# A change to a kernel

A Trainium2 kernel in raw Bass. Each change is traced through the code before it is run; then its result is given, and at the end why.

## The inputs

The reference program's inputs, by name, type and shape:

~~~text
L0_attn_x: float32 [16, 256, 128]
L0_attn_w_norm: float32 [128]
L0_attn_W_in: float32 [128, 384]
L0_attn_lambda_log: float32 [128]
L0_attn_W_out: float32 [128, 128]
L0_ffn_weight: float32 [128, 128]
L0_ffn_disha: float32 [64, 128]
L1_attn_time_mix_k: float32 [128]
L1_attn_time_mix_v: float32 [128]
L1_attn_time_mix_r: float32 [128]
L1_attn_time_decay: float32 [128]
L1_attn_time_first: float32 [128]
L1_attn_Wk: float32 [128, 128]
L1_attn_Wv: float32 [128, 128]
L1_attn_Wr: float32 [128, 128]
L1_attn_Wo: float32 [128, 128]
L1_attn_ln_w: float32 [128]
L1_attn_ln_b: float32 [128]
L1_ffn_ln1_w: float32 [128]
L1_ffn_ln1_b: float32 [128]
L1_ffn_ln2_w: float32 [128]
L1_ffn_ln2_b: float32 [128]
L1_ffn_conv_w: float32 [128, 1, 3]
L1_ffn_attn_w: float32 [128, 384]
L1_ffn_proj_w: float32 [128, 128]
L1_ffn_router_w: float32 [128, 4]
L1_ffn_expert_wv: float32 [4, 128, 1024]
L1_ffn_expert_proj: float32 [4, 512, 128]
~~~

## The kernel

This version passes the check below. Parts that the changes do not touch are left out, as marked.

~~~python
from contextlib import ExitStack
import concourse.bass as bass
from concourse import mybir
F32 = mybir.dt.float32
BF16 = mybir.dt.bfloat16
I32 = mybir.dt.int32
U32 = mybir.dt.uint32
ALU = mybir.AluOpType
ACT = mybir.ActivationFunctionType
AX_X = mybir.AxisListType.X
ds = bass.ds
P = 128
B, T, C = 16, 256, 128
TOK = B * T
NT = TOK // P
CH = 512
NCH = TOK // CH
TPC = CH // P
SPC = CH // T
H, D = 16, 8
E, FF = 4, 512
FB = FF // P
GROUPS_G = 2
GT = NT // GROUPS_G
GB = GT + E - 1
NB = GROUPS_G * GB
LN_EPS, RMS_EPS = 1e-5, 1e-6
SCALE = float(D) ** -0.5
Q_PART = (0, 0, 0, 1, 1, 2)
K_PART = (0, 1, 2, 0, 1, 0)
MAX_ROW = 96
LANES = 4
PARAMS = ["w_norm", "lambda_log", "mix_k", "mix_v", "mix_r", "decay", "first", "ln_w", "ln_b",
          "ln1_w", "ln1_b", "ln2_w", "ln2_b", "conv0", "conv1", "conv2"]
GROUPS = ((0, 0, 4), (0, 4, 4), (1, 0, 8), (0, 8, 4), (0, 12, 4), (1, 8, 8))
NG = len(GROUPS)
NS = 12
class Signal:
    def __init__(self, sem, per=1):
        self.sem, self.per = sem, per
    def start(self, eng):
        eng.sem_inc(self.sem, 2 * self.per)
    def done(self, c, n=None):
        return (c + 2) * self.per + (self.per if n is None else n)
    def freed(self, c):
        return (c + 1) * self.per
class Fixed:
    def __init__(self, sem):
        self.sem = sem
class Lanes:
    def __init__(self, sems, per):
        self.sems, self.per = sems, per
# ... lines 53 to 55 left out
    def wait_done(self, eng, u, turn):
        eng.wait_ge(self.sems[u], (turn + 2) * self.per)
    def wait_freed(self, eng, u, turn):
        eng.wait_ge(self.sems[u], (turn + 1) * self.per)
def run_steps(eng, n, step, lag, period=2):
    lo = (lag + period - 1) // period * period
    hi = lo + (n - lo) // period * period
    def fixed(s):
        step(s, lambda l: (s - l, (s - l) % period, (s - l) // period), lambda l: 0 <= s - l < n)
    for s in range(lo):
        fixed(s)
    if hi > lo:
        with eng.Fori(0, (hi - lo) // period) as i:
            for w in range(lo, lo + period):
                step(i * period + w,
                     lambda l: (i * period + (w - l), (w - l) % period, i + (w - l) // period),
                     lambda l: True)
    for s in range(hi, n + lag):
        fixed(s)
START = {"A": 0, "B": NCH + 1, "C": 2 * NCH + 1, "D": 3 * NCH + 1, "F": 0, "G": NCH // GROUPS_G + 2}
def dense(parts):
    for s in range(START["D"] + NCH + 4):
        for stage, lag, part in parts:
            c = s - START[stage] - lag
            if 0 <= c < NCH:
                part(c, c % 2, c // 2)
def in_turn(eng, n, parts, period=2):
    def step(s, at, live):
        for lag, part in parts:
            if live(lag):
                part(*at(lag))
    run_steps(eng, n, step, max(lag for lag, _ in parts), period)
def model_kernel(nc, x_in, params_in, w_in, w_out, w_ffn, disha2, w_kvr, w_o, w_qk, w_v, w_proj,
# ... lines 89 to 94 left out
    with ExitStack() as ctx:
# ... lines 96 to 99 left out
        def signal(name, per=1):
            return Signal(sem(name), per)
        X = sb("X", [P, NT, C])
        XRES = sb("XRES", [P, NT, C])
        Y = sb("Y", [P, NT, C])
        V = sb("V", [P, NT, C])
        XA = V
        bn = sb("bn", [P, NT, 6])
        mean, var, half = (sb(k, [P, NT]) for k in ("mean", "var", "half"))
        tv, rsq, nt = (sb(k, [P, 2, NT]) for k in ("tv", "rsq", "nt"))
        r1, rs = rsq[:, 0, :], rsq[:, 1, :]
        rp1, mr = (sb(k, [P, NT]) for k in ("rp1", "mr"))
# ... lines 112 to 117 left out
        W_o = sb("W_o", [P, C])
# ... lines 119 to 121 left out
        W_router = sb("W_router", [P, E])
        ident = sb("ident", [P, P])
        ident_b = sb("ident_b", [P, P], BF16)
        rope = sb("rope", [P, 2, T])
        masks = sb("masks", [P, 2, P])
        masks_b = sb("masks_b", [P, 2, 4, P], BF16)
# ... lines 128 to 132 left out
        ones = sb("ones", [P, T])
# ... lines 134 to 145 left out
        QS = stack_q[:].bitcast(BF16).rearrange("p (l h t) -> p l h t", l=LANES, h=H)
# ... lines 147 to 149 left out
        KS = stack_k[:].bitcast(BF16).rearrange("p (l h t) -> p l h t", l=LANES, h=H)
        Vx = sb("Vx", [P, 2, 2, H, 32])
        Pt = mix[:].rearrange("p u n t -> p (u n t)")[:, 0:2048].rearrange("p (u n) -> p u n", u=2)
        M = sb("M", [P, 2, 2, H])
# ... lines 154 to 157 left out
        HN = Y
# ... lines 159 to 172 left out
        xTg, sg, glu, gT = ta, tr, gv, ga
        before = sb("before", [P, P])
        before_b, ones_b = (sb(k, [P, P], BF16) for k in ("before_b", "ones_b"))
# ... lines 176 to 185 left out
        ps = ctx.enter_context(nc.psum_tensor("ps", [P, 8, 512], F32))
        def par(name):
            k = PARAMS.index(name)
            return params[:, k:k + 1]
        ld_x = [sem(f"ld_x{c}") for c in range(NCH)]
        ld_w = sem("ld_w")
        N_W, N_W2 = 6, 11
        ld_w2 = sem("ld_w2")
        ld_e = sem("ld_e")
        prep = sem("prep")
        prep_act = sem("prep_act")
        prep_pool = sem("prep_pool")
        N_POOL = 7
# ... lines 199 to 205 stand in the diff
        s_mmA = signal("s_mmA", 3)
        s_actA = signal("s_actA", 5)
        s_rv = signal("s_rv")
        s_uu = signal("s_uu")
        s_y = signal("s_y")
        s_dif = signal("s_dif")
        s_mix = signal("s_mix", 3)
        s_mmC = signal("s_mmC", 3)
        s_sig = signal("s_sig")
        s_kvC = signal("s_kvC", 4)
        s_conv = signal("s_conv", 3)
        s_mmD = signal("s_mmD", 5)
        s_rot = signal("s_rot", 4)
        s_full = signal("s_full", 2)
        s_hi = signal("s_hi", 4)
        s_lo = signal("s_lo", 4)
        s_v = signal("s_v")
        s_st = Lanes([sem(f"s_st{u}") for u in range(2)], 32)
        s_ldst = Lanes([sem(f"s_ldst{u}") for u in range(LANES)], 16 * 12)
        s_mrow = Lanes([sem(f"s_mrow{u}") for u in range(LANES)], 32)
        s_use = signal("s_use")
        s_S = signal("s_S", NS)
        s_max = signal("s_max", NS)
        s_mT = signal("s_mT")
        s_mp = signal("s_mp", 2)
        s_ST = signal("s_ST", NG)
        s_exp = signal("s_exp", NG)
        s_pv = signal("s_pv", NG)
        s_yr = signal("s_yr", 2)
        s_yT = signal("s_yT", 2)
        s_rden = signal("s_rden", 2)
        s_yn = signal("s_yn", 2)
        s_vx = signal("s_vx")
        s_sum = signal("s_sum")
        zeroed = sem("zeroed")
        s_turnG, s_xTG, s_rt, s_lg = (signal(k) for k in ("s_turnG", "s_xTG", "s_rt", "s_lg"))
# ... lines 242 to 247 left out
        s_bT, s_hT, s_up, s_silu, s_glu, s_gT, s_gTc, s_dn, s_yc = (
            signal(k) for k in ("s_bT", "s_hT", "s_up", "s_silu", "s_glu", "s_gT", "s_gTc", "s_dn", "s_yc"))
        s_fin = sem("s_fin")
        stored = sem("stored")
        XS0 = {k: NCH * n for n, k in enumerate("ABCDG")}
        TR0 = {k: NCH * n for n, k in enumerate("ABCDF")}
        RES0 = {k: NCH * n for n, k in enumerate("ACF")}
# ... lines 255 to 263 left out
        def _(sp):
            for s in (s_st, s_ldst, s_mrow, s_hs, s_yo):
                s.start(sp)
            for c in range(NCH):
                sp.dma_start(X[:, c * TPC:(c + 1) * TPC, :], x_tiles[:, c * TPC:(c + 1) * TPC, :])\
                  .then_inc(ld_x[c], 16)
            def store_parts(c, u, turn):
                for n in range(2):
# ... lines 272 to 301 stand in the diff
            def block_rows(tensors, k):
                return tensors[k // GB][k % GB * P:(k % GB + 1) * P, :]
            for s in range(NB + 4):
                if s < NB:
                    u = s % LANES
                    if s % GB == 0:
                        sp.wait_ge(scattered[s // GB], 16 * GT)
# ... lines 309 to 314 left out
            for c in range(NCH):
                sp.wait_ge(s_fin, c + 1)
                sp.dma_start(out_tiles[:, c * TPC:(c + 1) * TPC, :], XRES[:, c * TPC:(c + 1) * TPC, :])\
                  .then_inc(stored, 16)
            sp.wait_ge(stored, 16 * NCH)
        @block.gpsimd
        def _(pool):
            for s in (s_rv, s_dif, s_vx, s_full, s_sum, s_res):
# ... lines 323 to 332 stand in the diff
                pool.tensor_tensor(rv[:, u, :], tr[:, u, :], gv[:, u, :], ALU.mult).then_inc(s_rv.sem, 1)
            def shift(c, u, turn):
                pool.wait_ge(s_xT.sem, s_xT.done(TR0["C"] + c))
                pool.wait_ge(s_mix.sem, s_mix.freed(c))
                pool.tensor_tensor(dif[:, u, :].rearrange("p (s t) -> p s t", s=SPC), hp[:, u, :, 2:T + 2],
                                   hp[:, u, :, 1:T + 1], ALU.subtract).then_inc(s_dif.sem, 1)
            def rotate(c, u, turn):
                for n in range(2):
                    pool.wait_ge(s_rot.sem, s_rot.done(c, 2 * n + 2))
                    pool.wait_ge(s_lo.sem, s_lo.done(c - 1, n + 1))
                    pool.tensor_tensor(full[:, n, :], rot[:, n, 0, :], rot[:, n, 1, :], ALU.add)\
                        .then_inc(s_full.sem, 1)
# ... lines 345 to 361 stand in the diff
                    ins = pool.tensor_copy(
                        Vx[:, u % 2, kb, :, 0:D],
                        V[:, ds(b * 2 + kb, 1), :].rearrange("p o (h d) -> p (o h) d", h=H))
                ins.then_inc(s_vx.sem, 1)
            pool.wait_ge(s_v.sem, s_v.done(NCH - 1))
            in_turn(pool, B, [(0, spread_values)])
            def add_streams(c, u, turn):
                pool.wait_ge(s_new.sem, s_new.done(NEW0["F"] + c))
                pool.tensor_tensor(XRES[:, ds(c * TPC, TPC), :], X[:, ds(c * TPC, TPC), :],
                                   XA[:, ds(c * TPC, TPC), :], ALU.add).then_inc(s_sum.sem, 1)
            dense([("F", 2, add_streams)])
            for g in range(GROUPS_G):
                if g == 0:
                    pool.wait_ge(zeroed, 16 * GROUPS_G)
                pool.wait_ge(route_v, ROUTED[g])
                for t in range(g * GT, (g + 1) * GT):
                    pool.indirect_dma_start(
                        out=sorted_in[g], out_offset=bass.IndirectOffsetOnAxis(ap=pos[:, t:t + 1], axis=0),
                        in_=HN[:, t, :], in_offset=None).then_inc(scattered[g], 16)
            pool.wait_ge(s_sum.sem, s_sum.done(NCH - 1))
            for g in range(GROUPS_G):
                for u in range(2):
                    k = (g + 1) * GB
                    pool.wait_ge(s_yo.sems[u], 16 * (1 + (k + 1 - u) // 2))
                for t in range(g * GT, (g + 1) * GT):
                    pool.indirect_dma_start(
                        out=X[:, t, :], out_offset=None, in_=sorted_out[g],
                        in_offset=bass.IndirectOffsetOnAxis(ap=pos[:, t:t + 1], axis=0))\
# ... lines 390 to 396 stand in the diff
                    (W_ffn[:], w_ffn), (DISHA[:], disha2), (W_kvr[:], w_kvr), (W_o[:], w_o),
                    (W_qk[:], w_qk), (W_v[:], w_v), (W_proj[:], w_proj), (W_router[:], w_router),
                    (rope[:], rope_in), (masks[:], mask_in), (pick[:], pick_in),
                    (before[:], before_in), (block_at[:], block_in))):
                act.dma_start(dst, src).then_inc(ld_w if n < N_W else ld_w2, 16)
            act.wait_ge(ld_w, 16 * N_W)
# ... lines 403 to 408 stand in the diff
                    for sig, value in users:
                        act.wait_ge(sig.sem, value(c))
                    nc.scalar.copy(xT[:, u, :], ps[:, 0, :]).then_inc(s_xT.sem, 1)
                return part
            def scale_turned(stage, dst, w, b, users):
                def part(c, u, turn):
                    act.wait_ge(s_tr.sem, s_tr.done(TR0[stage] + c))
                    for sig, value in users:
                        act.wait_ge(sig.sem, value(c))
                    src, to = ps[:, 0, :], dst[:, u]
                    if dst is hp:
                        src, to = src.rearrange("p (s t) -> p s t", s=SPC), hp[:, u, :, 2:T + 2]
                    nc.scalar.activation(to, src, ACT.Identity, bias=par(b), scale=par(w)).then_inc(s_xT.sem, 1)
                return part
            def act_a(c, u, turn):
# ... lines 424 to 431 left out
            out_b = lambda c: s_out.freed(NEW0["B"] + c)
            def act_c(c, u, turn):
                act.wait_ge(s_mmC.sem, s_mmC.done(c, 3))
                act.wait_ge(s_kvC.sem, s_kvC.freed(c))
                nc.scalar.activation(rg[:, u, :], ps[:, 1 + 3 * u + 2, :], ACT.Sigmoid).then_inc(s_sig.sem, 1)
            pads = [(Fixed(prep_pool), lambda c: 2)]
            def split(c, u, turn):
                s_st.wait_freed(act, u, turn)
                for n in range(2):
                    act.wait_ge(s_full.sem, s_full.done(c, n + 1))
                    nc.scalar.copy(kq[:, u, n, 0, :], full[:, n, :]).then_inc(s_hi.sem, 1)
# ... lines 443 to 463 stand in the diff
                    nc.scalar.activation(Pt[:, g % 2, :].rearrange("p (k n) -> p k n", k=2),
                                         ps[:, 2 + 2 * (g % 2):4 + 2 * (g % 2), :], ACT.Exp,
                                         scale=SCALE).then_inc(s_exp.sem, 1)
                    if g in (3, 5):
                        half = 0 if g == 3 else 1
# ... lines 469 to 475 stand in the diff
                act.wait_ge(s_rt.sem, s_rt.freed(c))
                nc.scalar.activation(xTg[:, u, :], ps[:, 1, :], ACT.Identity, bias=par("ln2_b"),
                                     scale=par("ln2_w")).then_inc(s_xTG.sem, 1)
            def take_logits(c, u, turn):
                act.wait_ge(s_rt.sem, s_rt.done(c))
                nc.scalar.copy(logits[:, c * TPC:(c + 1) * TPC, :],
                               ps[:, 2 + u, 0:TPC * E].rearrange("p (t e) -> p t e", t=TPC)).then_inc(s_lg.sem, 1)
            dense([("F", 0, copy_turned("F", [(s_out, out_f)])), ("G", 0, scale_g), ("G", 1, take_logits)])
            def block_in_(k, u, turn):
                act.wait_ge(s_bT.sem, s_bT.done(k))
                act.wait_ge(s_up.sem, s_up.freed(k))
                nc.scalar.activation(hT[:, u, :], ps[:, 0, 0:P], ACT.Identity, bias=par("ln2_b"),
                                     scale=par("ln2_w")).then_inc(s_hT.sem, 1)
            def block_silu(k, u, turn):
                act.wait_ge(s_up.sem, s_up.done(k))
                act.wait_ge(s_glu.sem, s_glu.freed(k))
                nc.scalar.activation(sg[:, u, :], ps[:, 1 + u, :], ACT.Silu).then_inc(s_silu.sem, 1)
# ... lines 493 to 498 left out
        def _(dve):
# ... lines 500 to 513 left out
            def factors(stage, part):
# ... lines 515 to 528 left out
                if n == 2:
                    made.append(dve.tensor_scalar(tv[:, 1, t], var[:, t], 1.0 + eps2, LN_EPS * eps2,
                                                  ALU.mult, ALU.add))
                link(*made)
                link(dve.tensor_scalar(r.bitcast(I32), v.bitcast(I32), -0.5, float(0x5F3759DF), ALU.mult, ALU.add))
                for _ in range(3):
# ... lines 535 to 543 stand in the diff
                    if stage != "G":
                        dve.wait_ge(s_tr.sem, s_tr.freed(TR0[stage] + c))
                    for j in range(TPC):
                        x = source[stage][:, tiles(c, j), :].rearrange("p o c -> p (o c)")
                        to = HN[:, c * TPC + j, :] if stage == "G" else xs[:, u, j, :]
                        ins = dve.tensor_scalar(to, x, mean[:, tiles(c, j)],
                                                f[:, tiles(c, j)], ALU.subtract, ALU.mult)
                    ins.then_inc(s_xs.sem, 1)
                return part
            def add_product(stage):
                k0 = NEW0[stage]
                to = XA if stage == "F" else X
                def part(c, u, turn):
                    dve.wait_ge(s_out.sem, s_out.done(k0 + c))
# ... lines 558 to 563 stand in the diff
                    take_stats(to, c)
                    if (c + 1) % (NCH // 2) == 0:
                        factors({"A": "B", "B": "C", "C": "D", "F": "G"}[stage], c // (NCH // 2))
                return part
            for c in range(NCH):
                dve.wait_ge(ld_x[c], 16)
                take_stats(X, c)
                if (c + 1) % (NCH // 2) == 0:
                    factors("A", c // (NCH // 2))
            dve.wait_ge(ld_w, 16 * N_W)
            dve.wait_ge(prep_act, 3)
            dve.wait_ge(prep_pool, 1)
            dve.tensor_scalar(W_in[:], W_in[:], par("w_norm"), None, ALU.mult).then_inc(prep, 1)
            dve.tensor_scalar(lam[:, 1:2], lam[:, 0:1], -0.5, -0.5, ALU.mult, ALU.add).then_inc(prep, 1)
            dve.tensor_scalar(dec[:, 1:2], dec[:, 0:1], 0.5, 0.5, ALU.mult, ALU.add).then_inc(prep, 1)
            dve.wait_ge(prep, 3)
            dve.tensor_scalar(W_out[:], W_out[:], lam[:, 1:2], None, ALU.mult).then_inc(prep, 1)
            dve.tensor_scalar(decay_row[:], ones[:], dec[:, 1:2], None, ALU.mult).then_inc(prep, 1)
            dve.tensor_tensor(W_ffn[:], W_ffn[:], DISHA[:], ALU.add).then_inc(prep, 1)
            dve.tensor_copy(ident_b[:], ident[:]).then_inc(prep, 1)
            def recur(c, u, turn):
# ... lines 585 to 589 left out
                dve.wait_ge(s_out.sem, s_out.freed(NEW0["A"] + c))
# ... lines 591 to 616 left out
                dve.wait_ge(s_out.sem, s_out.freed(NEW0["C"] + c))
                dve.tensor_tensor(y[:, u, :], sk[:, u, :], rg[:, u, :], ALU.mult).then_inc(s_kvC.sem, 1)
            def convolve(c, u, turn):
                dve.wait_ge(s_xT.sem, s_xT.done(TR0["D"] + c))
# ... lines 621 to 636 left out
            def remainder(n):
                def part(c, u, turn):
                    dve.wait_ge(s_hi.sem, s_hi.done(c, n + 1))
                    dve.tensor_tensor(rem[:, n, :], full[:, n, :], kq[:, u, n, 0, :], ALU.subtract)\
                        .then_inc(s_lo.sem, 1)
                return part
            def low_parts(c, u, turn):
                s_st.wait_freed(dve, u, turn)
                for n in range(2):
                    dve.wait_ge(s_hi.sem, s_hi.done(c, n + 3))
                    dve.tensor_tensor(kq[:, u, n, 2, :], rem[:, n, :], kq[:, u, n, 1, :], ALU.subtract)\
# ... lines 648 to 661 stand in the diff
                    dve.wait_ge(s_mT.sem, s_mT.freed(b))
                if n < 4:
                    to, src = M[:, u, 0, 4 * n:4 * n + 4], ps[:, n % 2, :].rearrange("p (h k) -> p h k", h=4)
                else:
                    h = 2 * (n - 4)
                    to, src = M[:, u, 1, h:h + 2], ps[:, n % 2, :].rearrange("p (h k) -> p h k", h=2)
                dve.tensor_reduce(to, src, AX_X, ALU.max).then_inc(s_max.sem, 1)
            def normalise(b, half):
                u = half
                dve.wait_ge(s_yT.sem, s_yT.done(b, half + 1))
                o = ps[:, 7, :].rearrange("p (g q j c) -> p g q j c", g=2, q=2, j=4)
                dve.reciprocal(rden[:, u], o[:, :, :, :, D]).then_inc(s_rden.sem, 1)
                dve.wait_ge(s_rden.sem, s_rden.done(b, half + 1))
                for q in range(2):
                    to = Y[:, ds(b * 2 + q, 1), half * 64:half * 64 + 64]
                    ins = dve.tensor_tensor(
                        to.rearrange("p o (g j d) -> p (o g) j d", g=2, j=4), o[:, :, q, :, 0:D],
                        rden[:, u, :, q, :].rearrange("p g (j d) -> p g j d", d=1).to_broadcast([P, 2, 4, D]),
                        ALU.mult)
                ins.then_inc(s_yn.sem, 1)
            def minus_max(b, u, turn):
                dve.wait_ge(s_mT.sem, s_mT.done(b))
                s_mrow.wait_freed(dve, u, turn)
                dve.tensor_scalar(mp[:, u, 0, :], ps[0:H, 7, 0:T], -1.0, None, ALU.mult).then_inc(s_mp.sem, 1)
                dve.wait_ge(s_mp.sem, s_mp.done(b, 1))
                dve.scalar_tensor_tensor(out=mp[:, u, 1, :], in0=ps[0:H, 7, 0:T], scalar=-1.0,
                                         in1=mp[:, u, 0, :], op0=ALU.mult, op1=ALU.subtract)\
                    .then_inc(s_mp.sem, 1)
            def attend(s, at, live):
                for n in range(NS):
# ... lines 692 to 704 stand in the diff
                g = c // (NCH // GROUPS_G)
                t = slice(g * GT, (g + 1) * GT)
                k = slice(g * GB, (g + 1) * GB)
                wide = lambda a: a.rearrange("p (t e) -> p t e", e=1).to_broadcast([P, GT, E])
                over = lambda a: a.rearrange("p (t e) -> p t e", t=1).to_broadcast([P, GT, E])
# ... lines 710 to 740 left out
                link(dve.tensor_scalar(expf[:, k], block_at[:], starts[:, 1:2], None, ALU.is_ge))
                for e in range(2, E):
                    link(dve.scalar_tensor_tensor(out=expf[:, k], in0=block_at[:], scalar=starts[:, e:e + 1],
                                                  in1=expf[:, k], op0=ALU.is_ge, op1=ALU.add))
                link(dve.tensor_scalar(exp_i[:, k], expf[:, k], float(FF), None, ALU.mult))
            routes = [0]
            dense([("F", 2, add_product("F")), ("G", 0, scale_inputs("G")), ("G", 2, route)])
            def block_glu(k, u, turn):
                dve.wait_ge(s_silu.sem, s_silu.done(k))
                dve.wait_ge(s_gT.sem, s_gT.freed(k))
                dve.tensor_tensor(glu[:, u, :], sg[:, u, :], ps[:, 3 + u, :], ALU.mult).then_inc(s_glu.sem, 1)
            def block_out(k, u, turn):
                dve.wait_ge(s_dn.sem, s_dn.done(k))
# ... lines 754 to 763 left out
        def _(pe):
# ... lines 765 to 767 left out
            def turn(stage):
                def part(c, u, turn_):
                    pe.wait_ge(s_xT.sem, s_xT.done(TR0[stage] + c - 1))
                    if stage == "F":
                        pe.wait_ge(s_yn.sem, s_yn.done(B - 1))
                    else:
                        pe.wait_ge(s_xs.sem, s_xs.done(XS0[stage] + c))
                    for j in range(TPC):
                        src = Y[:, c * TPC + j, :] if stage == "F" else xs[:, u, j, :]
                        ins = pe.transpose(ps[:, 0, j * P:(j + 1) * P], src, ident[:])
                    ins.then_inc(s_tr.sem, 1)
                return part
            def product(stage, a, w, ready):
                k0 = NEW0[stage]
                def part(c, u, turn_):
                    ready(c)
                    pe.wait_ge(s_new.sem, s_new.freed(k0 + c) if stage in "BF" and c > 0 else s_new.done(k0 + c - 1))
                    for j in range(TPC):
                        ins = pe.matmul(ps[:, out_bank(stage, u), j * C:(j + 1) * C], a[:, u, j * P:(j + 1) * P], w[:],
                                        start=(j == 0), stop=True, skip_group_check=True)
                    ins.then_inc(s_out.sem, 1)
                return part
# ... lines 790 to 792 left out
                pe.wait_ge(s_xT.sem, s_xT.done(TR0["A"] + c))
# ... lines 794 to 801 left out
                    pe.wait_ge(s_new.sem, s_new.done(NEW0["B"] + NCH - 1))
# ... lines 803 to 806 left out
            def project_d(c, u, turn_):
# ... lines 808 to 815 left out
                for j in range(TPC):
                    ins = pe.matmul(ps[:, 5, j * C:(j + 1) * C], hc[:, u, j * P:(j + 1) * P], W_v[:],
                                    start=(j == 0), stop=True, skip_group_check=True)
                ins.then_inc(s_mmD.sem, 1)
            def weights_there(c, u, turn_):
                if c == 0:
                    pe.wait_ge(ld_w2, 16 * N_W2)
            dense([("A", 3, product("A", y, W_out, lambda c: pe.wait_ge(s_y.sem, s_y.done(c)))),
# ... lines 824 to 832 stand in the diff
                if n < 4:
                    pe.matmul(bank, ident_b[:], masks_b[:, 0].rearrange("p k c -> p (k c)"), start=True, stop=False,
                              skip_group_check=True)
                    for k in range(4):
                        ins = pe.matmul(bank[:, k * P:(k + 1) * P], QS[0:MAX_ROW, lane, 4 * n + k, 0:P],
                                        KS[0:MAX_ROW, lane, 4 * n + k, 0:P], start=False, stop=True,
                                        skip_group_check=True)
                else:
# ... lines 841 to 843 left out
                    for k in range(2):
                        ins = pe.matmul(bank[:, k * T:(k + 1) * T], QS[0:MAX_ROW, lane, h + k, P:T],
# ... lines 846 to 865 left out
            def weigh(b, u, g):
                kb, h0, nh = GROUPS[g]
                pe.wait_ge(s_exp.sem, s_exp.done(b, g + 1))
                if g in (0, 3):
                    pe.wait_ge(s_yr.sem, s_yr.done(b, g // 3))
                w = T - kb * P
                for k in range(nh):
                    h = h0 + k
                    j, q = h % 4, h // 4 % 2
                    ins = pe.matmul(ps[32 * j:32 * j + 32, 6, q * T + kb * P:(q + 1) * T], Vx[:, u, kb, h, :],
                                    Pt[:, g % 2, k * w:(k + 1) * w], start=(g % 3 == 0), stop=(kb == 1),
                                    skip_group_check=True)
                ins.then_inc(s_pv.sem, 1)
            def turn_outputs(b, half):
                pe.wait_ge(s_yn.sem, s_yn.done(b, half))
                pe.wait_ge(s_yr.sem, s_yr.done(b, half + 1))
# ... lines 882 to 921 stand in the diff
                for j in range(TPC):
                    ins = pe.transpose(ps[:, 1, j * P:(j + 1) * P], HN[:, c * TPC + j, :], ident[:])
                ins.then_inc(s_turnG.sem, 1)
            def logits_g(c, u, turn_):
                pe.wait_ge(s_xTG.sem, s_xTG.done(c))
                pe.wait_ge(s_lg.sem, s_lg.freed(c))
                for j in range(TPC):
                    ins = pe.matmul(ps[:, 2 + u, j * E:(j + 1) * E], xTg[:, u, j * P:(j + 1) * P], W_router[:],
                                    start=(j == 0), stop=True, skip_group_check=True)
                ins.then_inc(s_rt.sem, 1)
            def count_g(c, u, turn_):
                if (c + 1) % (NCH // GROUPS_G):
                    return
                g = c // (NCH // GROUPS_G)
                pe.wait_ge(route_v, ONE_HOT[g])
                o = oh_b[:, g * GT:(g + 1) * GT, :].rearrange("p t e -> p (t e)")
                pe.matmul(ps[:, 4, 0:GT * E], before_b[:], o, start=True, stop=True)
                pe.matmul(ps[:, 5, 0:GT * E], ones_b[:], o, start=True, stop=True).then_inc(s_cnt, 1)
            dense([("F", 1, product("F", xT, W_proj, lambda c: pe.wait_ge(s_xT.sem, s_xT.done(TR0["F"] + c)))),
                   ("F", 0, turn("F")), ("G", 2, count_g), ("G", 1, logits_g), ("G", 0, turn_g)])
            pe.wait_ge(ld_e, 32)
            pe.wait_ge(route_v, ROUTED[-1] + E)
            def block_turn(k, u, turn_):
                s_hs.wait_done(pe, u, turn_)
                pe.wait_ge(s_hT.sem, s_hT.done(k - 1))
                pe.transpose(ps[:, 0, 0:P], hs[:, u, :], ident[:]).then_inc(s_bT.sem, 1)
            def block_up(k, u, turn_, e):
                pe.wait_ge(s_hT.sem, s_hT.done(k))
                pe.wait_ge(s_glu.sem, s_glu.freed(k))
                for n in range(2):
                    ins = pe.matmul(ps[:, 1 + 2 * n + u % 2, :], hT[:, u % 2, :], W_up[:, ds(e * 2 + n * FF, FF)],
# ... lines 953 to 980 left out
def kernel(**inputs):
# ... lines 982 to 986 left out
    F = "L1_ffn_"
# ... lines 988 to 999 left out
    before = (q < k).astype(np.float32)
# ... lines 1001 to 1012 left out
        "before": before, "block": np.tile(np.arange(GB, dtype=np.float32) * P, (P, 1)),
# ... lines 1014 to 1016 left out
    for name, a in arrays.items():
        a = np.ascontiguousarray(a)
        data[f"in_{name}"] = a
        args.append(nc.dram_tensor(f"in_{name}", a.shape, mybir.dt.from_np(a.dtype), kind="ExternalInput").ap())
# ... lines 1021 to 1024 left out
~~~

## The check

Each version is built for the chip and then run in the instruction-level simulator with its race detector on. The run must end, and the outputs must be finite and agree with the reference within bounds. A version can fail by a data race, a semaphore race, a deadlock, NaN or inf, wrong values, a read of memory that it has not written, or a refusal by the build. The simulator fills memory that was never written with NaN and refuses most reads of bytes that still belong to an earlier tile.

## Change 1, to the kernel above

~~~diff
--- before.py
+++ after.py
@@ -199,7 +199,7 @@
         stat_v = sem("stat_v")
         s_xs = signal("s_xs")
         s_new = signal("s_new")
-        s_res = signal("s_res")
+        s_res, s_res2 = signal("s_res"), signal("s_res2")
         s_tr = signal("s_tr")
         s_xT = signal("s_xT")
         s_out = signal("s_out")
@@ -272,30 +272,40 @@
                     sp.wait_ge(s_lo.sem, s_lo.done(c, n + 3))
                     sp.dma_start(qk_dram[n, :, :, ds(c * CH, CH)].rearrange("a p t -> p a t"),
                                  kq[:, u, n, :, :]).then_inc(s_st.sems[u], 16)
-            sp.wait_ge(prep_pool, 4)
+            sp.wait_ge(prep_pool, 3)
             for g in range(GROUPS_G):
                 sp.dma_start(sorted_in[g].rearrange("(p n) c -> p (n c)", p=P), stack_q[:, 0:GB * C])\
                   .then_inc(zeroed, 16)
-            dense([("D", 2, store_parts)])
             def load_stack(b, u, turn):
-                sp.wait_ge(s_ST.sem, s_ST.per * (b - LANES + 3) if not isinstance(b, int) else
-                           max(s_ST.per * (b - LANES + 3), 1))
+                if not isinstance(b, int) or b >= LANES:
+                    sp.wait_ge(s_ST.sem, s_ST.done(b - LANES))
                 for n, (dst, split) in enumerate(((QS, Q_PART), (KS, K_PART))):
                     for k, part in enumerate(split):
                         sp.dma_start(
                             dst[D * k:D * (k + 1), u, :, :],
                             qk_dram[n, part, :, ds(b * T, T)].rearrange("(h d) t -> d h t", d=D),
                         ).then_inc(s_ldst.sems[u], 16)
+            def first_stacks(c, u, turn):
+                if c * SPC >= LANES:
+                    return
+                if c == 0:
+                    sp.wait_ge(prep_pool, N_POOL)
+                    sp.wait_ge(zeroed, 16 * GROUPS_G)
+                s_st.wait_done(sp, u, turn)
+                for b in range(c * SPC, (c + 1) * SPC):
+                    load_stack(b, b % LANES, b // LANES)
+            def other_stacks(b, u, turn):
+                if not isinstance(b, int) or b >= LANES:
+                    load_stack(b, u, turn)
             def max_rows(b, u, turn):
                 sp.wait_ge(s_mp.sem, s_mp.done(b))
                 for r in range(2):
                     sp.dma_start(QS[MAX_ROW + r:MAX_ROW + r + 1, u, :, :], mp[:, u, r, :])\
                       .then_inc(s_mrow.sems[u], 16)
+            dense([("D", 3, store_parts), ("D", 4, first_stacks)])
             for u in range(2):
                 s_st.wait_done(sp, u, NCH // 2 - 1)
-            sp.wait_ge(prep_pool, N_POOL)
-            sp.wait_ge(zeroed, 16 * GROUPS_G)
-            in_turn(sp, B, [(0, load_stack), (2, max_rows)], LANES)
+            in_turn(sp, B, [(0, other_stacks), (2, max_rows)], LANES)
             sp.wait_ge(s_ST.sem, s_ST.done(B - 1))
             sp.dma_start(W_up, w_up).then_inc(ld_e, 16)
             sp.dma_start(W_down, w_down).then_inc(ld_e, 16)
@@ -323,10 +333,15 @@
                 s.start(pool)
             fills = ((ones[:], 1.0), (hp[:], 0.0), (stack_q[:], 0.0), (stack_k[:], 0.0), (Vx[:], 0.0),
                      (KS[MAX_ROW:MAX_ROW + 2, :, :, :], 1.0), (Vx[:, :, :, :, D:D + 1], 1.0))
-            for n, (to, value) in enumerate(fills):
+            def fill(n):
                 if n:
                     pool.wait_ge(prep_pool, n)
-                pool.memset(to, value).then_inc(prep_pool, 1)
+                pool.memset(fills[n][0], fills[n][1]).then_inc(prep_pool, 1)
+            fill(0)
+            fill(1)
+            def fill_stacks(c, u, turn):
+                if c + 2 < len(fills):
+                    fill(c + 2)
             def gates(c, u, turn):
                 pool.wait_ge(s_actA.sem, s_actA.done(c, 5))
                 pool.wait_ge(s_uu.sem, s_uu.freed(c))
@@ -345,17 +360,14 @@
             def keep(stage):
                 def part(c, u, turn):
                     pool.wait_ge(s_xs.sem, s_xs.done(XS0[stage] + c))
-                    for n in range(c * TPC, (c + 1) * TPC):
-                        if stage == "D":
-                            ins = pool.tensor_scalar(XRES[:, n, :], X[:, n, :], mean[:, n:n + 1], r1[:, n:n + 1],
-                                                     ALU.subtract, ALU.mult)
-                        else:
-                            ins = pool.tensor_scalar(XRES[:, n, :], X[:, n, :], rp1[:, n:n + 1], mr[:, n:n + 1],
-                                                     ALU.mult, ALU.subtract)
+                    f = r1 if stage == "D" else rp1
+                    for n in range(c * TPC, c * TPC + TPC // 2):
+                        ins = pool.tensor_scalar(XRES[:, n, :], X[:, n, :], f[:, n:n + 1], mr[:, n:n + 1],
+                                                 ALU.mult, ALU.add)
                     ins.then_inc(s_res.sem, 1)
                 return part
-            dense([("A", 1, gates), ("A", 0, keep("A")), ("C", 0, keep("C")), ("C", 0, shift),
-                   ("D", 2, rotate), ("D", 0, keep("D"))])
+            dense([("A", 1, gates), ("A", 0, keep("A")), ("B", 0, fill_stacks), ("C", 1, shift), ("C", 0, keep("C")),
+                   ("D", 3, rotate), ("D", 0, keep("D"))])
             def spread_values(b, u, turn):
                 pool.wait_ge(s_pv.sem, s_pv.freed(b))
                 for kb in range(2):
@@ -390,7 +402,7 @@
                         .then_inc(gathered[t // TPC], 16)
         @block.scalar
         def _(act):
-            for s in (s_xT, s_actA, s_sig, s_hi, s_v, s_exp, s_yr, s_xTG, s_lg, s_hT, s_silu, s_gTc):
+            for s in (s_res2, s_xT, s_actA, s_sig, s_hi, s_v, s_exp, s_yr, s_xTG, s_lg, s_hT, s_silu, s_gTc):
                 s.start(act)
             for n, (dst, src) in enumerate((
                     (params[:], params_in), (W_in[:], w_in), (ident[:], ident_in), (W_out[:], w_out),
@@ -403,6 +415,14 @@
             nc.scalar.activation(first[:], par("first"), ACT.Exp).then_inc(prep_act, 1)
             nc.scalar.activation(lam[:, 0:1], par("lambda_log"), ACT.Tanh, scale=0.5).then_inc(prep_act, 1)
             nc.scalar.activation(dec[:, 0:1], par("decay"), ACT.Tanh, scale=0.5).then_inc(prep_act, 1)
+            def constants(c, u, turn):
+                copies = [(masks_b[:, :, k, :], masks[:]) for k in range(4)]
+                copies += [(before_b[:], before[:]), (ones_b[:], ones[:, 0:P])]
+                if c == 0:
+                    act.wait_ge(ld_w2, 16 * N_W2)
+                    act.wait_ge(prep_pool, 1)
+                if c < len(copies):
+                    nc.scalar.copy(*copies[c]).then_inc(prep_act, 1)
             def copy_turned(stage, users):
                 def part(c, u, turn):
                     act.wait_ge(s_tr.sem, s_tr.done(TR0[stage] + c))
@@ -443,21 +463,31 @@
                 for n in range(2):
                     act.wait_ge(s_lo.sem, s_lo.done(c, n + 1))
                     nc.scalar.copy(kq[:, u, n, 1, :], rem[:, n, :]).then_inc(s_hi.sem, 1)
+            def keep(stage):
+                def part(c, u, turn):
+                    act.wait_ge(s_xs.sem, s_xs.done(XS0[stage] + c))
+                    f = r1 if stage == "D" else rp1
+                    for n in range(c * TPC + TPC // 2, (c + 1) * TPC):
+                        ins = nc.scalar.activation(XRES[:, n, :], X[:, n, :], ACT.Identity, bias=mr[:, n:n + 1],
+                                                   scale=f[:, n:n + 1])
+                    ins.then_inc(s_res2.sem, 1)
+                return part
             def copy_values(c, u, turn):
                 act.wait_ge(s_mmD.sem, s_mmD.done(c, 5))
                 nc.scalar.copy(V[:, ds(c * TPC, TPC), :], ps[:, 5, :].rearrange("p (t c) -> p t c", t=TPC))\
                     .then_inc(s_v.sem, 1)
-            dense([("A", 1, act_a), ("A", 0, copy_turned("A", [(s_mmA, s_mmA.freed)])),
-                   ("B", 0, copy_turned("B", [(s_out, out_b)])),
-                   ("C", 1, act_c),
+            dense([("A", 1, act_a), ("A", 0, copy_turned("A", [(s_mmA, s_mmA.freed)])), ("A", 0, keep("A")),
+                   ("B", 0, copy_turned("B", [(s_out, out_b)])), ("B", 0, constants), ("C", 2, act_c),
                    ("C", 0, scale_turned("C", hp, "ln_w", "ln_b", pads + [(s_mix, s_mix.freed)])),
-                   ("D", 2, split), ("D", 1, copy_values),
+                   ("C", 0, keep("C")),
+                   ("D", 3, split), ("D", 2, copy_values),
                    ("D", 0, scale_turned("D", hp, "ln1_w", "ln1_b",
-                                         [(s_conv, s_conv.freed), (Fixed(s_mix.sem), lambda c: s_mix.done(NCH - 1))]))])
+                                         [(s_conv, s_conv.freed), (Fixed(s_mix.sem), lambda c: s_mix.done(NCH - 1))])),
+                   ("D", 0, keep("D"))])
             def attend(s, at, live):
-                if not live(1):
+                if not live(2):
                     return
-                b, u, turn = at(1)
+                b, u, turn = at(2)
                 for g in range(NG):
                     act.wait_ge(s_ST.sem, s_ST.done(b, g + 1))
                     act.wait_ge(s_pv.sem, s_pv.done(b, g - 1))
@@ -469,7 +499,7 @@
                         act.wait_ge(s_pv.sem, s_pv.done(b, 3 * half + 3))
                         act.wait_ge(s_yT.sem, s_yT.done(b, half - 1))
                         nc.scalar.copy(yr[:, half, :], ps[:, 6, :]).then_inc(s_yr.sem, 1)
-            run_steps(act, B, attend, 1)
+            run_steps(act, B, attend, 2)
             out_f = lambda c: s_out.freed(NEW0["F"] + c)
             def scale_g(c, u, turn):
                 act.wait_ge(s_turnG.sem, s_turnG.done(c))
@@ -535,9 +565,10 @@
                     link(dve.scalar_tensor_tensor(out=w, in0=r, scalar=-0.5, in1=v, op0=ALU.mult, op1=ALU.mult))
                     link(dve.tensor_tensor(w, w, r, ALU.mult))
                     link(dve.scalar_tensor_tensor(out=r, in0=w, scalar=1.5, in1=r, op0=ALU.add, op1=ALU.mult))
-                if stage in "AC":
+                if stage in "ACD":
                     link(dve.tensor_scalar(rp1[:, t], r1[:, t], 1.0, None, ALU.add),
-                         dve.tensor_tensor(mr[:, t], mean[:, t], r1[:, t], ALU.mult))
+                         dve.scalar_tensor_tensor(out=mr[:, t], in0=mean[:, t], scalar=-1.0, in1=r1[:, t],
+                                                  op0=ALU.mult, op1=ALU.mult))
             def scale_inputs(stage):
                 f = rs if stage in TWICE else r1
                 def part(c, u, turn):
@@ -558,6 +589,7 @@
                     kept = X if stage == "B" else XRES
                     if stage != "B":
                         dve.wait_ge(s_res.sem, s_res.done(RES0[stage] + c))
+                        dve.wait_ge(s_res2.sem, s_res2.done(RES0[stage] + c))
                     dve.tensor_tensor(to[:, ds(c * TPC, TPC), :], ps[:, out_bank(stage, u), :].rearrange("p (t c) -> p t c", t=TPC),
                                       kept[:, ds(c * TPC, TPC), :], ALU.add).then_inc(s_new.sem, 1)
                     dve.drain()
@@ -648,14 +680,9 @@
                         .then_inc(s_lo.sem, 1)
             dense([("A", 3, add_product("A")), ("A", 2, recur), ("A", 0, scale_inputs("A")),
                    ("B", 2, add_product("B")), ("B", 0, scale_inputs("B")),
-                   ("C", 3, add_product("C")), ("C", 2, states), ("C", 1, mixes), ("C", 0, scale_inputs("C")),
-                   ("D", 2, rotations), ("D", 1, convolve), ("D", 2, remainder(0)), ("D", 0, scale_inputs("D")),
-                   ("D", 2, remainder(1)), ("D", 2, low_parts)])
-            dve.wait_ge(ld_w2, 16 * N_W2)
-            for k in range(4):
-                dve.tensor_copy(masks_b[:, :, k, :], masks[:]).then_inc(prep, 1)
-            dve.tensor_copy(before_b[:], before[:]).then_inc(prep, 1)
-            dve.tensor_copy(ones_b[:], ones[:, 0:P]).then_inc(prep, 1)
+                   ("C", 4, add_product("C")), ("C", 3, states), ("C", 2, mixes), ("C", 0, scale_inputs("C")),
+                   ("D", 3, rotations), ("D", 2, convolve), ("D", 3, remainder(0)), ("D", 0, scale_inputs("D")),
+                   ("D", 3, remainder(1)), ("D", 3, low_parts)])
             def maximum(b, u, n):
                 dve.wait_ge(s_S.sem, s_S.done(b, n + 1))
                 if n == 0:
@@ -692,13 +719,13 @@
                     if live(0):
                         b, u, _ = at(0)
                         maximum(b, u % 2, n)
-                    if n == 2 and live(2):
-                        normalise(at(2)[0], 1)
-                if live(1):
-                    normalise(at(1)[0], 0)
-                if live(0):
-                    minus_max(*at(0))
-            run_steps(dve, B, attend, 2, LANES)
+                    if n == 1 and live(1):
+                        minus_max(*at(1))
+                    if n == 5 and live(3):
+                        normalise(at(3)[0], 1)
+                    if n == 9 and live(2):
+                        normalise(at(2)[0], 0)
+            run_steps(dve, B, attend, 3, LANES)
             def route(c, u, turn):
                 if (c + 1) % (NCH // GROUPS_G):
                     return
@@ -824,9 +851,9 @@
                    ("A", 1, project_a), ("A", 0, turn("A")),
                    ("B", 1, product("B", xT, W_ffn, lambda c: pe.wait_ge(s_xT.sem, s_xT.done(TR0["B"] + c)))),
                    ("B", 0, turn("B")), ("C", 0, weights_there),
-                   ("C", 3, product("C", y, W_o, lambda c: pe.wait_ge(s_kvC.sem, s_kvC.done(c)))),
-                   ("C", 1, project_c), ("C", 0, turn("C")), ("D", 1, project_d), ("D", 0, turn("D"))])
-            pe.wait_ge(prep, 13)
+                   ("C", 4, product("C", y, W_o, lambda c: pe.wait_ge(s_kvC.sem, s_kvC.done(c)))),
+                   ("C", 2, project_c), ("C", 0, turn("C")), ("D", 2, project_d), ("D", 0, turn("D"))])
+            pe.wait_ge(prep_act, 9)
             def scores(b, lane, n):
                 pe.wait_ge(s_max.sem, s_max.done(b, n - 1))
                 bank = ps[:, n % 2, :]
@@ -882,40 +909,41 @@
                 for k in range(4):
                     ins = pe.transpose(ps[:, 7, k * P:(k + 1) * P], yr[:, half, k * P:(k + 1) * P], ident[:])
                 ins.then_inc(s_yT.sem, 1)
+            def turn_maxima(b, u):
+                pe.wait_ge(s_max.sem, s_max.done(b))
+                for q in range(2):
+                    ins = pe.transpose(ps[0:H, 7, q * P:(q + 1) * P], M[:, u, q, :], ident[:])
+                ins.then_inc(s_mT.sem, 1)
             def attend(s, at, live):
                 if live(0):
-                    s_ldst.wait_done(pe, at(0)[1], at(0)[2])
-                if live(1):
-                    b1, lane1, turn1 = at(1)
-                    pe.wait_ge(s_vx.sem, s_vx.done(b1))
+                    b0, lane0, turn0 = at(0)
+                    s_ldst.wait_done(pe, lane0, turn0)
+                if live(2):
+                    b2, lane2, turn2 = at(2)
+                    pe.wait_ge(s_vx.sem, s_vx.done(b2))
+                    s_mrow.wait_done(pe, lane2, turn2)
                 for g in range(NG):
-                    if live(0) and g < 4:
-                        for n in range(3 * g, 3 * g + 3):
-                            scores(at(0)[0], at(0)[1], n)
-                    if g == 0 and live(2):
-                        b2 = at(2)[0]
-                        pe.wait_ge(s_mp.sem, s_mp.done(b2 + 1 if live(1) else b2))
-                        turn_outputs(b2, 1)
-                    if live(1):
-                        if g == 0:
-                            s_mrow.wait_done(pe, lane1, turn1)
-                        turned_scores(b1, lane1, g)
-                        if g > 0:
-                            weigh(b1, lane1 % 2, g - 1)
-                        if g == 4:
-                            pe.wait_ge(s_mp.sem, s_mp.done(b1))
-                            turn_outputs(b1, 0)
-                    if g == 4 and live(0):
-                        b0, lane0, _ = at(0)
-                        pe.wait_ge(s_max.sem, s_max.done(b0))
-                        if live(1):
-                            pe.wait_ge(s_yn.sem, s_yn.done(b1, 1))
-                        for q in range(2):
-                            ins = pe.transpose(ps[0:H, 7, q * P:(q + 1) * P], M[:, lane0 % 2, q, :], ident[:])
-                        ins.then_inc(s_mT.sem, 1)
-                if live(1):
-                    weigh(b1, lane1 % 2, NG - 1)
-            run_steps(pe, B, attend, 2, LANES)
+                    if live(0):
+                        scores(b0, lane0, 2 * g)
+                    if live(2):
+                        turned_scores(b2, lane2, g)
+                    if live(0):
+                        scores(b0, lane0, 2 * g + 1)
+                    if live(2) and g > 0:
+                        weigh(b2, lane2 % 2, g - 1)
+                    if g == 0 and live(1):
+                        if live(3):
+                            pe.wait_ge(s_yn.sem, s_yn.done(at(3)[0], 1))
+                        turn_maxima(at(1)[0], at(1)[1] % 2)
+                    if g == 2 and live(3):
+                        pe.wait_ge(s_mp.sem, s_mp.done(at(1)[0] if live(1) else B - 1))
+                        turn_outputs(at(3)[0], 1)
+                    if g == 4 and live(2):
+                        pe.wait_ge(s_mp.sem, s_mp.done(at(1)[0] if live(1) else B - 1))
+                        turn_outputs(b2, 0)
+                if live(2):
+                    weigh(b2, lane2 % 2, NG - 1)
+            run_steps(pe, B, attend, 3, LANES)
             def turn_g(c, u, turn_):
                 pe.wait_ge(s_xTG.sem, s_xTG.done(c - 1))
                 pe.wait_ge(s_xs.sem, s_xs.done(XS0["G"] + c))
~~~

### Trace

1. Hunks, in order.
 - `s_res2` is a new Signal.
 - SP waits `prep_pool` 3 instead of 4. `store_parts` moves to lag 3, and `first_stacks` loads blocks 0 to 3 into QS/KS inside the dense pass. `other_stacks` loads the rest.
 - Pool fills 2 to 6 move into stage B. `keep` is halved on Pool and its formula changes; `shift` and `rotate` move one lag later.
 - ACT gets `s_res2.start`, `constants` (masks_b, before_b, ones_b, `prep_act`), its half of `keep`, later lags, and attention lag 2.
 - DVE computes negated `mr`, now for D too. It waits `s_res2`, takes later C/D lags, loses the `ld_w2` wait and six copies, and runs attention at lag 3.
 - PE takes later lags, waits `prep_act` 9 instead of `prep` 13, and gets a new attention order over banks 0 to 7.

2. Does SP read only filled memory? NCH=8, SPC=2, LANES=4. The third fill is `stack_q`, so `prep_pool` 3 covers the `zeroed` source. `first_stacks` waits `N_POOL` = 7 and `zeroed` 32 before writing the stacks. Pool reaches the fills at s=9 to 13, and nothing before needs SP's later work. This closes.

3. Can `first_stacks` read DRAM too early? D starts at s=25. Store c=0 is at s=28; at s=29 SP issues store 1, then waits lane 0 turn 0: (0+2)*32 = 64. Store 2, which also increments lane 0, is issued at s=30, after that wait. Blocks 0 and 1 are the columns of chunk 0. Chunk 1 goes the same way through lane 1, and c=2 returns early. Later loads follow `s_st.wait_done(sp, u, 3)`, value 160. No different increment can meet these waits.

4. Is the halved `keep` right? `mr` = -mean*r1, so X*rp1 + mr equals X + (X-mean)*r1, and D gives X*r1 + mr. Pool takes tiles 4c and 4c+1, ACT 4c+2 and 4c+3. `add_product` waits both signals at the same RES0 index; A, C, D occupy 0, 8, 16 on both engines. `factors("D", 0)` rewrites `mr` at C c=3, after both waits for chunk 3, so the old readers are finished. The ACT operands are fp32 [P,1] columns. This holds.

5. Does `constants` cover its readers? ACT waits `ld_w2` and `prep_pool` 1 at c=0. Six copies bring `prep_act` from 3 to 9. PE waits 9, covering masks_b, before_b and ones_b. `block_at` on DVE lost its direct wait, but DVE has by then waited on PE work issued after `weights_there`. This closes.

6. Do the new lags deadlock at the C/D border? ACT at s=25 runs `act_c`(6), then D's `scale_turned`(0), which waits `s_mix.done(7)`. `mixes`(7) now runs on DVE at s=26. It follows `states`(6), which needs `act_c`(6), earlier in ACT's s=25. It also needs `shift`(7), on Pool at s=25 from the xT of s=24. PE's `project_c`(6) precedes its D turn. No cycle.

7. Attention, middle trip s: SP loads s after `s_ST.done(s-4)`, made at PE step s-2. `minus_max`(s-1) runs on DVE at n=1, after PE's `turn_maxima` at g=0. `normalise`(s-3,1) is at n=5, after PE's g=2 scores 4 and 5. `normalise`(s-2,0) is at n=9, after g=4 scores 8 and 9. Bank 7 alternates under `s_yn` and `s_mp`. At the tail `B - 1` replaces the dead block. No cycle appears.

8. What went with `pe.wait_ge(prep, 13)`? The last `prep` increments came from DVE copies after its whole dense pass, so this wait also put attention after every DVE read of stage D PSUM. `prep_act` 9 is reached during stage B. Does anything else now hold the first scores back?
 - `s_ldst` lane 0: block 0's loads are issued by SP at s=29, after stores 0 and 1 only. Formerly SP loaded it after all stores, which was a second ordering.
 - `s_max.done(b, n - 1)`: for b=0, n=0 the value is 23 and for n=1 it is 24. `start` gives 2*12 = 24, so both pass if DVE starts its signals at the head of its stream, as Pool and ACT visibly do. That DVE line is left out.
 - Step 0 has only `live(0)`, so no `s_vx`, `s_mrow` or `s_mp` wait applies.

9. Which banks do those scores hit? `ps[:, n % 2, :]`: n=0 bank 0, n=1 bank 1. Bank 0's last D reader is ACT's turned copy for c=7. `convolve`(7) waits for it and `project_d`(7) depends on that convolve, so bank 0 closes.
 Bank 1: `project_d` makes five increments per chunk, the fifth being V in bank 5. The other four products are consumed by `rotations` on DVE (`s_rot`, 4). Their banks are in left-out lines 808 to 815; bank 0 is the transposes' and bank 5 is V's. The layout of five products ending at bank 5 points to banks 1 to 4.

10. Timing on the last chunk: PE runs `project_d`(7) at s=34 and has no further dense work. DVE runs `rotations`(7) at s=35. PE proceeds through `prep_act` 9 and the long-filled `s_ldst` to scores (0,0), then (0,1) into bank 1. No printed wait links that to `rotations`(7). The Trainium skill's PSUM page says TensorE writing a bank while VectorE reads the same bank and quadrant is a collision the hardware does not arbitrate. Ordering must come from semaphores, and the engines run independent streams.

11. The other D banks: scores n=2 need a real `s_max` increment, which follows DVE's dense pass. `turned_scores` into banks 2 to 5 comes two steps later, after `s_vx`, which follows `s_v` of chunk 7. Only bank 1 is open.

12. Weighing: the SP, keep and constants changes close, and no cycle was found. The remaining fault is the lost DVE-to-PE ordering, which leaves scores (0,1) unordered against the last rotations in bank 1. It rests on the unseen bank numbers, though the visible layout favours it. The forecast is a data race in PSUM, met at the start of attention.

Verdict before the run: it fails with a data race (chance of passing: 23 in 100).

### Result

The version failed with a data race.

~~~text
PsumBankConflict: PSUM bank conflict (core 0): DVE READ(ps) and the earlier PE WRITE(ps) both use PSUM bank 1, partitions 0-31, and nothing orders them: the earlier instruction is PE instruction #342 and engine DVE is only synchronized with PE instructions through #329.
Prior Instruction I-4384 :  PE Matmult wait:S[s_max]>=24 out=[dt.float32@ps_set+512:[[4096, 128], [1, 512]]] in=[dt.bfloat16@masks_b_set:[[1024, 128], [1, 512]], dt.bfloat16@ident_b_set:[[128, 128], [1, 128]]] start_tensor_calc=True stop_tensor_calc=False tile_size=(128, 128) tile_position=(0, 0) 
Current Instruction I-2840 : DVE TensorTensor wait:S[s_full]>=17 out=[dt.float32@mix_set:[[3072, 128], [1, 512]]] in=[dt.float32@ps_set+512:[[4096, 128], [1, 512]], dt.float32@rope_set:[[512, 128], [0, 2], [1, 256]]] op=AluOpType.mult  update:S[s_rot]++1
~~~

## Trying a fix

Steps 8 to 10 found it: the PE Matmult, `s_max` >=24, is scores(0,1); the DVE read, `s_full` >=17, is rotations(7), still on bank 1. `prep_act` 9 does not order them. PE must wait for the last `s_rot` increment, which follows those reads.

~~~diff
--- before.py
+++ after.py
@@ -855,4 +855,5 @@
                    ("C", 2, project_c), ("C", 0, turn("C")), ("D", 2, project_d), ("D", 0, turn("D"))])
             pe.wait_ge(prep_act, 9)
+            pe.wait_ge(s_rot.sem, s_rot.done(NCH - 1))
             def scores(b, lane, n):
                 pe.wait_ge(s_max.sem, s_max.done(b, n - 1))
~~~

`s_rot.done(7)` is 40: 8 from the start and 4 for each of 8 chunks, so no later increment exists and every rotation read is finished. The rotations need no PE work after `project_d`(7), so no deadlock is added. Bank 0 and bank 5 are already ordered. The remaining risk is a fault in the reordered attention that this race hid, or an alias in left-out lines. Chance of passing: 77 in 100.

The patched version passed the check.

The run confirms that the one wait removes the reported conflict and adds no deadlock; the patched version was not run on a chip. It cures the fault, giving up only an overlap of the first scores with rotations from banks that they do not use. The passing check reported no second fault. Naming the read as rotations(7), and letting its last increment cover every rotation read and need no later PE work, rest on left-out lines.

## Why change 1 failed

The rule is in the message and on the Trainium skill's PSUM page: accesses by two engines to one bank and quadrant need a semaphore between them, since the hardware does not arbitrate. Before the change `pe.wait_ge(prep, 13)` supplied it, as its last increments came from copies behind DVE's whole dense pass. The stack loads supplied it a second time: SP issued block 0's loads only after all stores, the last of which waits for low parts that DVE makes from the last rotations, and PE waits for those loads. The change replaced the `prep` wait with `prep_act` 9 and moved these loads to s=29, so both orderings were lost. On a chip the fault could do harm too: scores could overwrite a projection before it is read.

The trace in hindsight. Steps 8 to 10 decided it: the lost `prep` wait, `s_max` 24 already met by the start increments, and `scores` n=1 in bank 1 against the rotations.

The values 23, 24, 64, 160, s=34 and s=35 recount correctly.

Step 9 took banks 1 to 4 from layout, the lines being left out; the message settles bank 1 only. Step 8's head-of-stream start on DVE also rested on an unseen line, and PE passing the `s_max` wait of 24 supports it. Step 6's dependence of `states` on `act_c`, and step 9's closing of bank 0 through `convolve`, remain on left-out lines; the patched version passed with neither touched.

To carry over. When a prologue's copies move to another engine and the consumer's wait moves with them, list what else the old semaphore value implied, here that DVE had finished reading the PSUM banks which PE reuses next.
